# A change to a kernel

A Trainium2 kernel in raw Bass. Each change is traced through the code before it is run; then its result is given, and at the end why.

## The inputs

From the reference program:

~~~python
kernel_name = 'mk_gnn_preln_d4_gnn_r8_85c12c'
~~~

The reference program's inputs, by name, type and shape:

~~~text
x: float32 [6250, 128]
src: int32 [100000]
dst: int32 [100000]
edge_attr_128: float32 [100000, 128]
L0_gnn_W1: float32 [128, 64]
L0_gnn_b1: float32 [64]
L0_gnn_W2: float32 [64, 128]
L0_gnn_b2: float32 [128]
L0_gnn_gamma: float32 [128]
L0_gnn_beta: float32 [128]
L1_gnn_W1: float32 [384, 128]
L1_gnn_b1: float32 [128]
L1_gnn_W2: float32 [128, 128]
L1_gnn_b2: float32 [128]
L1_gnn_U1: float32 [256, 128]
L1_gnn_ub1: float32 [128]
L1_gnn_U2: float32 [128, 128]
L1_gnn_ub2: float32 [128]
L1_gnn_gamma: float32 [128]
L1_gnn_beta: float32 [128]
L2_gnn_W: float32 [128, 128]
L2_gnn_attn: float32 [1, 256]
L3_gnn_weight: float32 [128, 128]
L3_gnn_att: float32 [1, 4, 64]
~~~

## The kernel

This version passes the check below. Parts that the changes do not touch are left out, as marked.

~~~python
from contextlib import ExitStack
import concourse.bass as bass
from concourse import mybir
F32 = mybir.dt.float32
BF16 = mybir.dt.bfloat16
I32 = mybir.dt.int32
ALU = mybir.AluOpType
ACT = mybir.ActivationFunctionType
AX = mybir.AxisListType.X
P = 128
D = 128
N, E = 6250, 100000
BLOCKS = -(-N // P)
NB = 52
# ... lines 15 to 17 left out
LASTBASE = E - P
REST = E - (TILES - 1) * P
CH = -(-TILES // P)
PAIRS = TILES + BLOCKS - 1
HP = PAIRS // 2
R = 10
H = 5
ITERS = PAIRS // R
ROW = 132
# ... lines 27 to 33 left out
SG = -(-SC // R) * R
# ... lines 35 to 43 left out
def repeat(eng, times, body, *tallies, peel=1):
    for k in range(peel):
        before = [t.n for t in tallies]
        body(k)
    start = [t.n for t in tallies]
    per = [n - b for n, b in zip(start, before)]
    with eng.Fori(peel, times) as i:
        for t, k in zip(tallies, per):
            t.lead = (i - peel) * k
        body(i)
    for t, n, k in zip(tallies, start, per):
        t.lead, t.n = 0, n + k * (times - peel)
# ... lines 56 to 62 stand in the diff
               L1_gnn_ub2, L1_gnn_gamma, L1_gnn_beta, L2_gnn_W, L2_gnn_attn, L3_gnn_weight, L3_gnn_att, out):
    with ExitStack() as ctx:
        def sb(name, shape, dt=F32):
            return ctx.enter_context(nc.sbuf_tensor(name, shape, dt))
        def sem(name):
            return ctx.enter_context(nc.semaphore(name))
        def ring(name, n):
            return [sem(f"{name}{k}") for k in range(n)]
        table0 = nc.dram_tensor("table0", [NB * P, D], F32, kind="Internal").ap()
        table1 = nc.dram_tensor("table1", [NB * P, D], F32, kind="Internal").ap()
        table2 = nc.dram_tensor("table2", [NB * P, 130], F32, kind="Internal").ap()
        table3 = nc.dram_tensor("table3", [NB * P, 4], F32, kind="Internal").ap()
        messages = nc.dram_tensor("messages", [E, ROW], F32, kind="Internal").ap()
# ... lines 76 to 81 left out
        ACC = sb("ACC", [P, NB, 130])
        BT = sb("BT", [P, NB, D])
        CT = sb("CT", [P, NB, D])
# ... lines 85 to 89 left out
        iota = sb("iota", [P, PAIRS])
        lane = sb("lane", [P, 1])
        lanes = sb("lanes", [P, CH])
        ident = sb("ident", [P, P])
# ... lines 94 to 96 left out
        dst_rel = sb("dst_rel", [P, PAIRS])
        pay = sb("pay", [P, PAIRS, 2])
        src_idx = sb("src_idx", [P, PAIRS], I32)
        pos_idx = sb("pos_idx", [P, PAIRS], I32)
        regs = sb("regs", [P, PAIRS], I32)
        s_shift = sb("s_shift", [P, PAIRS])
        payS = sb("payS", [P, PAIRS, 2])
        dst_idx = pos_idx
        src_relS = dst_rel
        maskS = src_idx[:, :].bitcast(F32)
        rows = sb("rows", [P, R, ROW])
        mrow = sb("mrow", [P, R, ROW])
        edge = sb("edge", [P, R, D])
# ... lines 110 to 115 stand in the diff
        small = sb("small", [P, 16, NB])
        st = mrow[:, :, :].rearrange("p r f -> p (r f)")[:, 0:NB * 6].rearrange("p (b s) -> p b s", s=6)
        tw = turned[:, :, :, :].rearrange("p a b f -> p (a b f)")
        hT, rT = tw[:, 0:512], tw[:, 512:1024]
# ... lines 120 to 131 stand in the diff
        dstF = accw[:, 2688:3584].rearrange("p (c e) -> p c e", e=P)
        hiT = accw[:, 3584:4480]
# ... lines 134 to 155 left out
        W1abu, W1c = WA[:, 0:3, :], WA[:, 3, :]
# ... lines 157 to 160 left out
        sv, lm, wgt, sc_mx = misc[:, 0:10], misc[:, 10:20], misc[:, 20:30], misc[:, 30:31]
        negm, m_all, fade, m_run, sc_top = misc[:, 31:33], misc[:, 33:35], misc[:, 35:37], misc[:, 37:39], misc[0:1, 39:40]
# ... lines 163 to 165 left out
        scan_idx = pay_flat[:, 0:SG].bitcast(I32)
# ... lines 167 to 170 left out
        g4 = edge[:, :, :].rearrange("p r f -> p (r f)")[:, 0:4 * R].rearrange("p (r f) -> p r f", f=4)
        mrow_flat = mrow[:, :, :].rearrange("p r f -> p (r f)")
        SN = mrow_flat[:, 0:416].rearrange("p (b f) -> p b f", f=8)
# ... lines 174 to 191 left out
        s_dve = sem("s_dve")
# ... lines 193 to 206 left out
        s_hist = sem("s_hist")
        s_ahead = sem("s_ahead")
# ... lines 209 to 215 stand in the diff
        s_diff, s_diffa = sem("s_diff"), sem("s_diffa")
        s_xnew = ring("s_xnew", 4)
# ... lines 218 to 231 stand in the diff
            sem(n) for n in ("s_u1", "s_u1c", "s_u2", "s_zin", "s_zl", "s_z1", "s_u3", "s_u3c", "s_u4", "s_u4c"))
        s_bn, s_bnsum, s_bnsd = sem("s_bn"), sem("s_bnsum"), sem("s_bnsd")
# ... lines 234 to 238 left out
        s_wgt, s_oh2, s_seg2, s_acc2 = (sem(n) for n in ("s_wgt", "s_oh2", "s_seg2", "s_acc2"))
# ... lines 240 to 242 left out
        s_cum, s_cump, s_got3, s_carry, s_carryp = (sem(n) for n in ("s_cum", "s_cump", "s_got3", "s_carry", "s_carryp"))
# ... lines 244 to 253 left out
        def _(sp):
# ... lines 255 to 264 left out
            sp.dma_start(X[0:TAIL, BLOCKS - 1, :], x[(BLOCKS - 1) * P:N, :]).then_inc(s_x, 16)
            sp.wait_ge(s_h[0], NB)
            sp.dma_start(table0.rearrange("(b j) f -> j b f", j=P), Hn[:, :, :]).then_inc(s_tab[0], 16)
            if LAST > 0:
                sp.wait_ge(s_p1a, GROUPS)
# ... lines 270 to 291 stand in the diff
                sp.dma_start(table2.rearrange("(b j) f -> j b f", j=P), ACC[:, :, :]).then_inc(s_tab[2], 16)
                sp.dma_start(score2.rearrange("(b j) -> j b", j=P), small[:, 8, :],
# ... lines 294 to 296 left out
            if LAST > 2:
# ... lines 298 to 307 left out
                sp.dma_start(table3.rearrange("(b j) f -> j b f", j=P), SN[:, :, 0:4]).then_inc(s_tab[3], 16)
# ... lines 309 to 312 left out
                sp.wait_ge(s_filled, 16 * BLOCKS)
# ... lines 314 to 319 left out
            sp.dma_start(out[(BLOCKS - 1) * P:N, :], X[0:TAIL, BLOCKS - 1, :]).then_inc(s_out, 16)
            sp.wait_ge(s_out, 32)
        @block.gpsimd
        def _(pool):
            idx_steps = Tally(pool, s_idx)
            nc.gpsimd.iota(tmpp.bitcast(I32), pattern=[[1, PAIRS]], base=0, channel_multiplier=0).then_inc(s_const, 1)
            nc.gpsimd.iota(count_i[:, :], pattern=[[0, 1]], base=0, channel_multiplier=1).then_inc(s_const, 1)
            nc.gpsimd.memset(X[:, :, :], 0.0).then_inc(s_pad, 1)
            def stage(ring_idx, table, at):
                pool.sem_inc(s_idle, 1)
# ... lines 330 to 345 stand in the diff
                for h in range(2):
                    gather(table0, i, h, src_idx, 0, s_seg0, D)
            repeat(pool, ITERS, sum0, idx_steps)
            if LAST < 1:
                return
            pool.wait_ge(s_tables, 2)
            pool.wait_ge(s_tab[1], 16)
# ... lines 353 to 370 stand in the diff
            if LAST < 2:
                return
            pool.wait_ge(s_tables, 4)
            pool.wait_ge(s_tab[2], 16)
            def attend(i):
                for h in range(2):
                    gather(table2, i, h, dst_idx, 2, s_seg2, 130)
            repeat(pool, ITERS, attend, idx_steps)
            if LAST < 3:
                return
            pool.wait_ge(s_scan, 64)
# ... lines 382 to 388 stand in the diff
                nc.gpsimd.indirect_dma_start(mx_node[:, b, :], None, seg_max[:, :],
                                             bass.IndirectOffsetOnAxis(end_idx[:, b:b + 1], 0)
# ... lines 391 to 403 left out
        def _(pe):
            def turn7(a, order):
                pe.wait_ge(s_ask0, order)
                for c in range(CH):
                    last = nc.tensor.transpose(PS[c // 4][:, c % 4 * P:c % 4 * P + P], a[:, c, :], ident[:, :])
                last.then_inc(s_pe0, 1)
            def count_below(order):
                pe.wait_ge(s_ask0, order)
                for half in range(2):
                    for c in range(CH):
                        last = nc.tensor.matmul(PS[2 + half][:, 0:HP], onesb[:, :], gbf[:, c, half * HP:half * HP + HP],
                                                start=(c == 0), stop=(c == CH - 1))
                last.then_inc(s_pe0, 1)
            def pick(a, order):
                pe.wait_ge(s_ask0, order)
                for half in range(2):
                    for c in range(CH):
                        last = nc.tensor.matmul(PS[2 + half][:, 0:HP], a[:, c, :], sel[:, c, half * HP:half * HP + HP],
                                                start=(c == 0), stop=(c == CH - 1))
                last.then_inc(s_pe0, 1)
# ... lines 424 to 433 left out
            def place(i):
                for q in range(2):
# ... lines 436 to 444 left out
                    for t in range(POSB):
                        last = nc.tensor.matmul(PS[5][:, 0:BLOCKS], onesb[:, :], oh8[q][:, t, :], start=(t == 0),
                                                stop=(t == POSB - 1))
                    last.then_inc(s_ahead, 1)
# ... lines 449 to 452 left out
            def turn_group(a, to):
                for q in range(4):
                    last = nc.tensor.transpose(to[:, q * P:q * P + P], a[:, q * P:q * P + P], ident[:, :])
                return last
            pe.wait_ge(s_w[0], 16 * 6)
            def mlp0(i):
# ... lines 459 to 463 left out
                if not first(i):
                    pe.wait_ge(s_e0c, i)
                for q in range(4):
                    last = nc.tensor.matmul(PS[5][:, q * P:q * P + P], rT[0:65, q * P:q * P + P], W0_2,
# ... lines 468 to 483 stand in the diff
            pe.wait_ge(s_w[1], 16 * 13)
            nc.tensor.transpose(PS[7][:, 0:P], W1_2, ident[:, :]).then_inc(s_fold, 1)
            pe.wait_ge(s_folded, 1)
            nc.tensor.matmul(PS[6][:, 0:D], tw[:, 0:D], U1b, start=True, stop=True)
            nc.tensor.matmul(PS[6][:, D:2 * D], b1_2.to_broadcast([P, P]), U1b, start=True, stop=True
                             ).then_inc(s_fold, 1)
            pe.wait_ge(s_folded, 2)
            def project(k, i, weights, width, used):
# ... lines 492 to 494 left out
                if not first(i):
                    pe.wait_ge(used, i)
                for q in range(4):
                    last = nc.tensor.matmul(PS[2 + q][:, 0:width], hT[:, q * P:q * P + P], weights,
                                            start=True, stop=True)
# ... lines 500 to 530 stand in the diff
                pe.wait_ge(s_put1, i + 1)
                turn_group(group, PS[7]).then_inc(s_u1, 1)
                pe.wait_ge(s_u1c, i + 1)
                for q in range(4):
                    last = nc.tensor.matmul(PS[6][:, q * P:q * P + P], hT[:, q * P:q * P + P], W2U, start=True, stop=True)
                last.then_inc(s_u2, 1)
# ... lines 537 to 539 left out
                for q in range(4):
                    last = nc.tensor.matmul(PS[4][:, q * P:q * P + P], rT[:, q * P:q * P + P], U2w, start=True, stop=True)
                last.then_inc(s_u4, 1)
                pe.wait_ge(s_u4c, i + 1)
            repeat(pe, GROUPS, update)
            for k in range(2):
                pe.wait_ge(s_bn, k + 1)
                nc.tensor.matmul(PS[0][:, 0:D], ones[:, :], lnp[:, 0, :], start=True, stop=True).then_inc(s_bnsum, 1)
# ... lines 548 to 550 left out
            nc.tensor.transpose(PS[7][:, 0:P], WA[:, 0, :], ident[:, :]).then_inc(s_fold2, 1)
            pe.wait_ge(s_folded2, 1)
            nc.tensor.matmul(PS[6][:, 0:2], tw[:, 0:D], WA[:, 3, 0:2], start=True, stop=True).then_inc(s_fold2, 1)
            pe.wait_ge(s_folded2, 2)
            waf = WA[:, :, :].rearrange("p a f -> p (a f)")
            repeat(pe, GROUPS, lambda i: project(2, i, waf[:, 0:130], 130, s_p2c))
            def attend(i):
                for h in range(2):
                    pe.wait_ge(s_mx, 2 * i + h + 1)
                    nc.tensor.transpose(PS[6][0:1, 0:P], sc_mx, ident[:, :]).then_inc(s_mxt, 1)
# ... lines 561 to 568 stand in the diff
            pe.wait_ge(s_folded3, 1)
            repeat(pe, GROUPS, lambda i: project(3, i, waf[:, 0:136], 136, s_p3c))
            pe.wait_ge(s_cum, 1)
            nc.tensor.matmul(PS[6][:, 0:BLOCKS], upto, cnt_dst[:, 0:BLOCKS], start=True, stop=True)
            nc.tensor.matmul(PS[6][:, 64:64 + BLOCKS], ones[:, :], cnt_dst[:, 0:BLOCKS], start=True, stop=True
                             ).then_inc(s_cump, 1)
            for k, w in enumerate((4, 8, 4)):
                pe.wait_ge(s_carry, 2 * k + 1)
                nc.tensor.transpose(PS[5][0:w, 0:P], last_v[:, 0:w], ident[:, :])
                nc.tensor.transpose(PS[5][0:w, P:2 * P], last_c[:, 0:w], ident[:, :]).then_inc(s_carryp, 1)
                pe.wait_ge(s_carry, 2 * k + 2)
                nc.tensor.transpose(PS[5][:, 256:256 + w], carry_row[0:w, 0:P], ident[0:w, 0:w]).then_inc(s_carryp, 1)
        @block.scalar
        def _(act):
            done = Tally(act, s_act)
            def step(ins):
                done(ins)
                done.wait()
            def norm_h(k, after):
# ... lines 588 to 592 left out
                act.sem_inc(s_idleA, 1)
# ... lines 594 to 620 left out
            nc.scalar.activation(ACC[:, :, 0:D], ACC[:, :, 0:D], ACT.Square).then_inc(s_diffa, 1)
# ... lines 622 to 643 left out
            nc.scalar.activation(tw[:, 0:D], PS[7][:, 0:D], ACT.Copy).then_inc(s_folded, 1)
# ... lines 645 to 647 left out
            def project1(i):
                act.wait_ge(s_t, GROUPS * 1 + i + 1)
                nc.scalar.activation(hT, PS[7][:, :], ACT.Copy).then_inc(s_tc, 1)
                act.wait_ge(s_p, i + 1)
                act.sem_inc(s_idleA, 1)
                for q in range(4):
                    last = nc.scalar.activation(Hn[:, bass.ds(4 * i + q, 1), :].rearrange("p a f -> p (a f)"),
                                                PS[2 + q][:, 0:D], ACT.Copy)
                last.then_inc(s_p1a, 1)
            repeat(act, GROUPS, project1)
            def softplus_tail(v):
                o = lnp[:, 0:v.shape[1], :]
# ... lines 660 to 678 stand in the diff
                act.wait_ge(s_zin, i + 1)
                act.sem_inc(s_idleA, 1)
                softplus_tail(CT[:, bass.ds(4 * i, 4), :]).then_inc(s_zl, 1)
                act.wait_ge(s_u3, i + 1)
                nc.scalar.activation(rT, PS[5][:, :], ACT.Copy).then_inc(s_u3c, 1)
            repeat(act, GROUPS, update, done)
            act.wait_ge(s_bn, 3)
            nc.scalar.activation(lnp[:, 1, :], lnp[:, 1, :], ACT.Sqrt).then_inc(s_bnsd, 1)
# ... lines 687 to 694 left out
            nc.scalar.activation(tw[:, 0:D], PS[7][:, 0:D], ACT.Copy).then_inc(s_folded2, 1)
            act.wait_ge(s_fold2, 2)
            nc.scalar.activation(WA[:, 1, 0:2], PS[6][:, 0:2], ACT.Copy).then_inc(s_folded2, 1)
            def project2(i):
                act.wait_ge(s_t, GROUPS * 2 + i + 1)
                nc.scalar.activation(hT, PS[7][:, :], ACT.Copy).then_inc(s_tc, 1)
                act.wait_ge(s_p, GROUPS * 1 + i + 1)
                act.sem_inc(s_idleA, 1)
                for q in range(4):
                    last = nc.scalar.activation(ACC[:, bass.ds(4 * i + q, 1), :].rearrange("p a f -> p (a f)"),
                                                PS[2 + q][:, 0:130], ACT.Copy)
                last.then_inc(s_p2c, 1)
# ... lines 707 to 717 left out
            nc.scalar.activation(BT[:, :, :], BT[:, :, :], ACT.Exp).then_inc(s_fin2a, 1)
# ... lines 719 to 726 left out
            def project3(i):
# ... lines 728 to 731 left out
                for q in range(4):
                    nc.scalar.activation(BT[:, bass.ds(4 * i + q, 1), :].rearrange("p a f -> p (a f)"),
                                         PS[2 + q][:, 0:D], ACT.Copy)
                    last = nc.scalar.activation(SN[:, bass.ds(4 * i + q, 1), :].rearrange("p a f -> p (a f)"),
# ... lines 736 to 741 left out
        def _(dve):
            done = Tally(dve, s_dve)
            def step(ins):
                done(ins)
                done.wait()
# ... lines 747 to 785 left out
            for c in range(CH):
                last = v.tensor_scalar(sel[:, c, :], kpair, lanes[:, c:c + 1], None, ALU.is_equal)
# ... lines 788 to 835 left out
            for half in range(2):
                part = slice(half * HP, half * HP + HP)
# ... lines 838 to 851 left out
            def stats(A, after):
                with dve.Fori(0, GROUPS) as g:
                    for q in range(4):
                        v.bn_stats(st[:, bass.ds(4 * g + q, 1), :].rearrange("p a f -> p (a f)"),
                                   A[:, bass.ds(4 * g + q, 1), :].rearrange("p a f -> p (a f)")).then_inc(s_bns, 1)
# ... lines 857 to 878 left out
            def mlp0(i):
# ... lines 880 to 882 left out
                v.tensor_scalar(BT[:, bass.ds(4 * i, 4), :].rearrange("p a f -> p (a f)"), PS[5][:, :], 0.2, None,
                                ALU.mult).then_inc(s_e0c, 1)
# ... lines 885 to 908 stand in the diff
            step(v.tensor_tensor(ACC[:, :, 0:D], ACC[:, :, 0:D], spread(small[:, 5, :], NB), ALU.mult))
            v.tensor_tensor(ACC[:, :, 0:D], ACC[:, :, 0:D], Hn[:, :, :], ALU.subtract).then_inc(s_diff, 1)
            dve.wait_ge(s_diffa, 1)
            v.tensor_reduce(small[:, 5, :], ACC[:, :, 0:D], AX, ALU.add).then_inc(s_diff, 1)
# ... lines 913 to 928 left out
            def project1(i):
# ... lines 930 to 932 left out
                for q in range(4):
                    at = bass.ds(4 * i + q, 1)
                    v.tensor_tensor(BT[:, at, :].rearrange("p a f -> p (a f)"), PS[2 + q][:, D:2 * D], b1bc, ALU.add)
                    last = v.tensor_tensor(CT[:, at, :].rearrange("p a f -> p (a f)"), PS[2 + q][:, 2 * D:3 * D], ub1bc,
                                           ALU.add)
                last.then_inc(s_p1c, 1)
# ... lines 939 to 981 stand in the diff
                last = v.scalar_tensor_tensor(CT[:, b, :], b2Ubc, cnt_src[:, b:b + 1], CT[:, b, :], ALU.mult, ALU.add)
            last.then_inc(s_node1, 1)
            def update(i):
                put(ACC, i, s_put1, s_u1)
                at = CT[:, bass.ds(4 * i, 4), :].rearrange("p a f -> p (a f)")
                dve.wait_ge(s_u2, i + 1)
                v.tensor_tensor(at, at, PS[6][:, :], ALU.add).then_inc(s_zin, 1)
# ... lines 989 to 1001 left out
            def node_mean(A, order):
                step(v.tensor_scalar(A[:, BLOCKS - 1, :], A[:, BLOCKS - 1, :], real, None, ALU.mult))
                v.tensor_reduce(lnp[:, 0, :], A[:, 0:BLOCKS, :].rearrange("p b f -> p f b"), AX, ALU.add).then_inc(s_bn, 1)
# ... lines 1005 to 1010 left out
            v.tensor_scalar(lnp[:, 1, :], PS[0][:, 0:D], 1.0 / N, EPS, ALU.mult, ALU.add).then_inc(s_bn, 1)
# ... lines 1012 to 1039 left out
            v.memset(ACC[:, :, D], 1.0).then_inc(s_store2, 1)
# ... lines 1041 to 1044 left out
            step(v.memset(ACC[:, :, :], 0.0))
            dve.wait_ge(s_sc2, 32)
            def attend(i):
                for h in range(2):
                    part = slice(h * H, h * H + H)
# ... lines 1050 to 1063 stand in the diff
                    v.tensor_reduce(sc_mx, lm[:, part], AX, ALU.max).then_inc(s_mx, 1)
                    dve.wait_ge(s_mxt, 2 * i + h + 1)
# ... lines 1066 to 1068 left out
                    step(v.tensor_copy(m_all[:, h:h + 1], PS[6][:, 256:257]))
                    v.tensor_scalar(negm[:, h:h + 1], m_all[:, h:h + 1], -1.0, None, ALU.mult).then_inc(s_negm, 1)
# ... lines 1071 to 1088 stand in the diff
            dve.wait_ge(s_fin2a, 1)
            step(v.scalar_tensor_tensor(small[:, 6, :], small[:, 6, :], 9e-15, ACC[:, :, D], ALU.mult, ALU.add))
            step(v.reciprocal(small[:, 6, :], small[:, 6, :]))
            step(v.tensor_tensor(BT[:, :, :], ACC[:, :, 0:D], spread(small[:, 6, :], NB), ALU.mult))
            step(v.tensor_scalar(CT[:, :, :], BT[:, :, :], 0.0, None, ALU.max))
            v.tensor_scalar(BT[:, :, :], BT[:, :, :], 0.0, None, ALU.min).then_inc(s_fin2, 1)
# ... lines 1095 to 1114 left out
            v.tensor_scalar(upto, iota[:, 0:P], lane[:, 0:1], None, ALU.is_ge).then_inc(s_cum, 1)
# ... lines 1116 to 1134 left out
            step(v.tensor_tensor(cont, scan_dst, scan_prev, ALU.is_equal))
            step(v.tensor_scalar(contneg, cont, -1.0, 1e38, ALU.add, ALU.mult))
            step(v.tensor_reduce(all_cont, cont, AX, ALU.min))
            dve.wait_ge(s_p3c, GROUPS)
# ... lines 1139 to 1146 stand in the diff
            dve.wait_ge(s_got3, 2 * (SG // R))
            def segments(to, of, w, factor, whole, op0, op1, start, order):
                for c in range(w):
                    step(v.tensor_tensor_scan(to[:, :, c], factor, of[:, 0:SC, c], start, op0, op1))
                step(v.tensor_copy(last_v[:, 0:w], to[:, SC - 1, :]))
                v.tensor_copy(last_c[:, 0:w], whole.to_broadcast([P, w])).then_inc(s_carry, 1)
# ... lines 1153 to 1166 left out
            dve.wait_ge(s_mxnode, 16 * BLOCKS)
# ... lines 1168 to 1182 left out
            dve.wait_ge(s_sumnode, 16 * BLOCKS)
# ... lines 1184 to 1212 left out
~~~

## The check

Each version is built for the chip and then run in the instruction-level simulator with its race detector on. The run must end, and the outputs must be finite and agree with the reference within bounds. A version can fail by a data race, a semaphore race, a deadlock, NaN or inf, wrong values, a read of memory that it has not written, or a refusal by the build. The simulator fills memory that was never written with NaN and refuses most reads of bytes that still belong to an earlier tile.

## Change 1, to the kernel above

~~~diff
--- before.py
+++ after.py
@@ -56,7 +56,9 @@
 def first(i):
     return isinstance(i, int) and i == 0
 def landed(k, i):
-    return 16 * (ITERS * k + i)
+    return 16 * H * (ITERS * k + i)
+def halves(i):
+    return (((i, 0), None if first(i) else (i - 1, 1)), ((i, 1), (i, 0)))
 LAST = 3
 def gnn_kernel(nc, x, src, dst, edge_attr_128, L0_gnn_W1, L0_gnn_b1, L0_gnn_W2, L0_gnn_b2, L0_gnn_gamma,
                L0_gnn_beta, L1_gnn_W1, L1_gnn_b1, L1_gnn_W2, L1_gnn_b2, L1_gnn_U1, L1_gnn_ub1, L1_gnn_U2,
@@ -110,6 +112,7 @@
         onehot = sb("onehot", [P, R, P])
         turned = sb("turned", [P, H, 2, P])
         lnp = sb("lnp", [P, H, D])
+        key = sb("key", [P, R])
         idxs = sb("idxs", [P, R], I32)
         pidx = sb("pidx", [P, R], I32)
         WA = sb("WA", [P, 14, D])
@@ -120,12 +123,12 @@
         group = edge[:, 0:4, :].rearrange("p a f -> p (a f)")
         zgroup = edge[:, 4:8, :].rearrange("p a f -> p (a f)")
         PS = [ctx.enter_context(nc.psum_tensor(f"PS{k}", [P, 512], F32)) for k in range(8)]
-        def seg_ps(s):
-            return PS[s][:, 0:129]
-        def turn_ps(s):
-            return PS[s][:, 0:256]
-        def pre_ps(s):
-            return PS[2 + s][:, 0:D]
+        def seg_ps(h, q):
+            return PS[2 * h + q // 3][:, 160 * (q % 3):160 * (q % 3) + 129]
+        def turn_ps(q):
+            return PS[q // 2][:, 256 * (q % 2):256 * (q % 2) + 256]
+        def pre_ps(h, q):
+            return PS[3 + 2 * h + q // 4][:, D * (q % 4):D * (q % 4) + D]
         srcL = accw[:, 0:896].bitcast(I32).rearrange("p (c e) -> p c e", e=P)
         dstL = accw[:, 896:1792].bitcast(I32).rearrange("p (c e) -> p c e", e=P)
         srcF = accw[:, 1792:2688].rearrange("p (c e) -> p c e", e=P)
@@ -209,7 +212,7 @@
         s_placed = sem("s_placed")
         s_bns = sem("s_bns")
         s_idx = sem("s_idx")
-        s_row = ring("s_row", R)
+        s_row = ring("s_row", 2)
         s_t, s_tc, s_p = sem("s_t"), sem("s_tc"), sem("s_p")
         s_m0, s_r0, s_e0, s_e0c = (sem(n) for n in ("s_m0", "s_r0", "s_e0", "s_e0c"))
         s_oh0, s_seg0, s_acc0 = sem("s_oh0"), sem("s_seg0"), sem("s_acc0")
@@ -218,14 +221,14 @@
         s_put, s_put1 = sem("s_put"), sem("s_put1")
         s_fold, s_folded = sem("s_fold"), sem("s_folded")
         s_p1a, s_p1c = sem("s_p1a"), sem("s_p1c")
-        s_edge = ring("s_edge", R)
+        s_edge = ring("s_edge", 2)
         s_oh1 = sem("s_oh1")
         s_turn, s_turnedc = sem("s_turn"), sem("s_turnedc")
         s_pre = sem("s_pre")
         s_sum1 = sem("s_sum1")
         s_ln = sem("s_ln")
         s_msg = sem("s_msg")
-        s_sent = ring("s_sent", R)
+        s_sent = ring("s_sent", 2)
         s_oh1s, s_seg1, s_acc1, s_took = (sem(n) for n in ("s_oh1s", "s_seg1", "s_acc1", "s_took"))
         s_node1 = sem("s_node1")
         s_u1, s_u1c, s_u2, s_zin, s_zl, s_z1, s_u3, s_u3c, s_u4, s_u4c = (
@@ -270,22 +273,24 @@
                 sp.dma_start(table1.rearrange("(b j) f -> j b f", j=P), Hn[:, :, :]).then_inc(s_tab[1], 16)
                 sp.wait_ge(s_p1c, GROUPS)
                 def edge_rows(i):
-                    for j in range(R):
-                        at = sp.value_load(regs[32:33, bass.ds(R * i + j, 1)], min_val=0, max_val=LASTBASE)
+                    for h in range(2):
                         if not first(i):
-                            sp.wait_ge(s_turn, R * i - R + j + 1)
-                        sp.dma_start(edge[:, j, :], edge_attr_128[bass.ds(at, P), :]).then_inc(s_edge[j], 16)
+                            sp.wait_ge(s_turn, 2 * i - 1 + h)
+                        for j in range(h * H, h * H + H):
+                            at = sp.value_load(regs[32:33, bass.ds(R * i + j, 1)], min_val=0, max_val=LASTBASE)
+                            sp.dma_start(edge[:, j, :], edge_attr_128[bass.ds(at, P), :]).then_inc(s_edge[h], 16)
                 repeat(sp, ITERS, edge_rows)
-                for j in range(R):
-                    sp.wait_ge(s_sent[j], 16 * ITERS)
+                for h in range(2):
+                    sp.wait_ge(s_sent[h], landed(0, ITERS))
                 sp.wait_ge(s_tables, 3)
                 def message_rows(i):
-                    for j in range(R):
-                        at = sp.value_load(regs[96:97, bass.ds(R * i + j, 1)], min_val=0, max_val=LASTBASE)
+                    for h in range(2):
                         if not first(i):
-                            sp.wait_ge(s_seg1, R * i - R + j + 1)
-                            sp.wait_ge(s_took, 2 * i - 2 + j // H + 1)
-                        sp.dma_start(rows[:, j, :], messages[bass.ds(at, P), :]).then_inc(s_edge[j], 16)
+                            sp.wait_ge(s_seg1, 2 * i - 1 + h)
+                            sp.wait_ge(s_took, 2 * i - 1 + h)
+                        for j in range(h * H, h * H + H):
+                            at = sp.value_load(regs[96:97, bass.ds(R * i + j, 1)], min_val=0, max_val=LASTBASE)
+                            sp.dma_start(rows[:, j, :], messages[bass.ds(at, P), :]).then_inc(s_edge[h], 16)
                 repeat(sp, ITERS, message_rows)
             if LAST > 1:
                 sp.wait_ge(s_store2, 1)
@@ -330,16 +335,15 @@
                 idx_steps(nc.gpsimd.tensor_copy(ring_idx, table[:, bass.ds(at, H)]))
                 idx_steps.wait()
                 pool.sem_inc(s_idle, 1)
-            def gather(table, i, h, idx_table, k, used, width, ring_to=rows, by_half=False):
+            def gather(table, i, h, idx_table, k, used, width, ring_to=rows):
                 if not first(i):
-                    for j in range(h * H, h * H + H):
-                        pool.wait_ge(s_row[j], landed(k, i))
-                    pool.wait_ge(used, 2 * i - 1 + h if by_half else R * i - R + h * H + H)
+                    pool.wait_ge(s_row[h], landed(k, i))
+                    pool.wait_ge(used, 2 * i - 1 + h)
                 stage(idxs[:, h * H:h * H + H], idx_table, R * i + h * H)
                 for j in range(h * H, h * H + H):
                     nc.gpsimd.indirect_dma_start(ring_to[:, j, 0:width], None, table[:, :],
                                                  bass.IndirectOffsetOnAxis(idxs[:, j:j + 1], 0)
-                                                 ).then_inc(s_row[j], 16)
+                                                 ).then_inc(s_row[h], 16)
             pool.wait_ge(s_tables, 1)
             pool.wait_ge(s_tab[0], 16)
             def sum0(i):
@@ -353,18 +357,17 @@
             def scatter(i, h):
                 pool.wait_ge(s_msg, 2 * i + h + 1)
                 if not first(i):
-                    for j in range(h * H, h * H + H):
-                        pool.wait_ge(s_sent[j], 16 * i)
+                    pool.wait_ge(s_sent[h], landed(0, i))
                 stage(pidx[:, h * H:h * H + H], pos_idx, R * i + h * H)
                 for j in range(h * H, h * H + H):
                     nc.gpsimd.indirect_dma_start(messages[:, :], bass.IndirectOffsetOnAxis(pidx[:, j:j + 1], 0),
                                                  mrow[:, j, :], None, bounds_check=E - 1, oob_is_err=False
-                                                 ).then_inc(s_sent[j], 16)
+                                                 ).then_inc(s_sent[h], 16)
             def edges(i):
-                gather(table1, i, 0, src_idx, 1, s_sum1, D)
+                gather(table1, i, 0, src_idx, 1, s_msg, D)
                 if not first(i):
                     scatter(i - 1, 1)
-                gather(table1, i, 1, src_idx, 1, s_sum1, D)
+                gather(table1, i, 1, src_idx, 1, s_msg, D)
                 scatter(i, 0)
             repeat(pool, ITERS, edges, idx_steps, peel=2)
             scatter(ITERS - 1, 1)
@@ -382,7 +385,7 @@
             pool.wait_ge(s_tab[3], 16)
             def scores(i):
                 for h in range(2):
-                    gather(table3, i, h, scan_idx, 3, s_got3, 4, g4, by_half=True)
+                    gather(table3, i, h, scan_idx, 3, s_got3, 4, g4)
             repeat(pool, SG // R, scores, idx_steps)
             pool.wait_ge(s_segmax, 16)
             for b in range(BLOCKS):
@@ -468,16 +471,18 @@
                                             start=True, stop=True)
                 last.then_inc(s_e0, 1)
             repeat(pe, GROUPS, mlp0)
-            def segment(i, j, oh_ready, row_ready, row_count, used, done, src_rows):
-                pe.wait_ge(oh_ready, R * i + j + 1)
-                pe.wait_ge(row_ready[j], row_count)
-                if not (first(i) and j < H):
-                    pe.wait_ge(used, R * i + j + 1 - H)
-                nc.tensor.matmul(seg_ps(j % H), onehot[:, j, :], src_rows[:, j, 0:129], start=True, stop=True
-                                 ).then_inc(done, 1)
+            def segment(i, h, oh_ready, row_ready, row_count, used, done):
+                pe.wait_ge(oh_ready, 2 * i + h + 1)
+                pe.wait_ge(row_ready[h], row_count)
+                if not first(i):
+                    pe.wait_ge(used, 2 * i - 1 + h)
+                for q in range(H):
+                    last = nc.tensor.matmul(seg_ps(h, q), onehot[:, h * H + q, :], rows[:, h * H + q, 0:129],
+                                            start=True, stop=True)
+                last.then_inc(done, 1)
             def sum0(i):
-                for j in range(R):
-                    segment(i, j, s_oh0, s_row, landed(0, i + 1), s_acc0, s_seg0, rows)
+                for h in range(2):
+                    segment(i, h, s_oh0, s_row, landed(0, i + 1), s_acc0, s_seg0)
             repeat(pe, ITERS, sum0)
             if LAST < 1:
                 return
@@ -500,31 +505,31 @@
                 last.then_inc(s_p, 1)
             repeat(pe, GROUPS, lambda i: project(1, i, W1abu.rearrange("p a f -> p (a f)"), 3 * D, s_p1c))
             def edges(i):
-                blocks = {}
-                def combine(j):
-                    s = j % H
-                    pe.wait_ge(s_turnedc, R * i + j + 1)
-                    if not (first(i) and j < H):
-                        pe.wait_ge(s_sum1, R * i + j + 1 - H)
-                    nc.tensor.matmul(pre_ps(s), turned[:, s, 1, :], W1c, start=True, stop=False)
-                    nc.tensor.matmul(pre_ps(s), turned[:, s, 0, :], BT[:, bass.ds(blocks[j], 1), :].rearrange("p a f -> p (a f)"),
-                                     start=False, stop=True).then_inc(s_pre, 1)
-                for h in range(2):
-                    for j in range(h * H, h * H + H):
-                        blocks[j] = pe.value_load(regs[0:1, bass.ds(R * i + j, 1)], min_val=0, max_val=BLOCKS - 1)
-                        pe.wait_ge(s_oh1, R * i + j + 1)
-                        pe.wait_ge(s_edge[j], 16 * i + 16)
-                        if not (first(i) and j < 2):
-                            pe.wait_ge(s_turnedc, R * i + j - 1)
-                        nc.tensor.transpose(turn_ps(j % 2)[:, 0:P], onehot[:, j, :], ident[:, :])
-                        nc.tensor.transpose(turn_ps(j % 2)[:, P:2 * P], edge[:, j, :], ident[:, :]
-                                            ).then_inc(s_turn, 1)
-                    for j in range(h * H, h * H + H):
-                        combine(j)
+                for (_, h), before in halves(i):
+                    _, blocks = nc.values_load_multi_w_load_instructions(
+                        regs[0:1, bass.ds(R * i + h * H, H)], engines=[mybir.EngineType.PE], min_val=0,
+                        max_val=BLOCKS - 1)
+                    pe.wait_ge(s_oh1, 2 * i + h + 1)
+                    pe.wait_ge(s_edge[h], landed(0, i + 1))
+                    if before:
+                        pe.wait_ge(s_turnedc, 2 * i + h)
+                    for q in range(H):
+                        nc.tensor.transpose(turn_ps(q)[:, 0:P], onehot[:, h * H + q, :], ident[:, :])
+                        last = nc.tensor.transpose(turn_ps(q)[:, P:2 * P], edge[:, h * H + q, :], ident[:, :])
+                    last.then_inc(s_turn, 1)
+                    pe.wait_ge(s_turnedc, 2 * i + h + 1)
+                    if not first(i):
+                        pe.wait_ge(s_sum1, 2 * i - 1 + h)
+                    for q in range(H):
+                        nc.tensor.matmul(pre_ps(h, q), turned[:, q, 1, :], W1c, start=True, stop=False)
+                        last = nc.tensor.matmul(pre_ps(h, q), turned[:, q, 0, :],
+                                                BT[:, bass.ds(blocks[q], 1), :].rearrange("p a f -> p (a f)"),
+                                                start=False, stop=True)
+                    last.then_inc(s_pre, 1)
             repeat(pe, ITERS, edges)
             def sum1(i):
-                for j in range(R):
-                    segment(i, j, s_oh1s, s_edge, landed(1, i + 1), s_acc1, s_seg1, rows)
+                for h in range(2):
+                    segment(i, h, s_oh1s, s_edge, landed(1, i + 1), s_acc1, s_seg1)
             repeat(pe, ITERS, sum1)
             pe.wait_ge(s_node1, 1)
             def update(i):
@@ -561,8 +566,7 @@
                     pe.wait_ge(s_mnew, 2 * i + h + 1)
                     nc.tensor.matmul(PS[6][:, 256:257], ones[0:1, :], m_run[0:1, h:h + 1], start=True, stop=True
                                      ).then_inc(s_mbc, 1)
-                    for j in range(h * H, h * H + H):
-                        segment(i, j, s_oh2, s_row, landed(2, i + 1), s_acc2, s_seg2, rows)
+                    segment(i, h, s_oh2, s_row, landed(2, i + 1), s_acc2, s_seg2)
             repeat(pe, ITERS, attend)
             if LAST < 3:
                 return
@@ -660,19 +664,21 @@
                 step(nc.scalar.activation(o, v, ACT.Abs))
                 step(nc.scalar.activation(o, o, ACT.Exp, scale=-1.0))
                 return nc.scalar.activation(o, o, ACT.Ln, bias=1.0)
+            nc.scalar.preload_act_table_set("natural_log_exp_and_others")
             def edges(i):
                 for h in range(2):
-                    for j in range(h * H, h * H + H):
-                        act.wait_ge(s_turn, R * i + j + 1)
-                        if not (first(i) and j < H):
-                            act.wait_ge(s_pre, R * i + j + 1 - H)
-                        nc.scalar.activation(turned[:, j % H, :, :].rearrange("p a f -> p (a f)"), turn_ps(j % 2),
-                                             ACT.Copy).then_inc(s_turnedc, 1)
-                    act.wait_ge(s_sum1, R * i + h * H + H)
+                    act.wait_ge(s_turn, 2 * i + h + 1)
+                    if not (first(i) and h == 0):
+                        act.wait_ge(s_pre, 2 * i + h)
+                    for bank, n in enumerate((512, 512, 256)):
+                        last = nc.scalar.activation(tw[:, 512 * bank:512 * bank + n], PS[bank][:, 0:n], ACT.Copy)
+                    last.then_inc(s_turnedc, 1)
+                    act.wait_ge(s_sum1, 2 * i + h + 1)
                     if not (first(i) and h == 0):
                         act.wait_ge(s_msg, 2 * i + h)
                     softplus_tail(rows[:, h * H:h * H + H, 0:D]).then_inc(s_ln, 1)
             repeat(act, ITERS, edges, done)
+            nc.scalar.preload_act_table_set("natural_log_exp_and_others")
             def update(i):
                 act.wait_ge(s_u1, i + 1)
                 nc.scalar.activation(hT, PS[7][:, :], ACT.Copy).then_inc(s_u1c, 1)
@@ -885,24 +891,30 @@
             repeat(dve, GROUPS, mlp0)
             v.memset(rows[:, :, D:ROW], 1.0)
             step(v.memset(ACC[:, :, :], 0.0))
+            def block_numbers(i, h, reg_row):
+                return nc.values_load_multi_w_load_instructions(
+                    regs[reg_row:reg_row + 1, bass.ds(R * i + h * H, H)], engines=[mybir.EngineType.DVE],
+                    min_val=0, max_val=BLOCKS - 1)[1]
             def sum_blocks(i, h, seg, acc, reg_row):
-                for j in range(h * H, h * H + H):
-                    b = dve.value_load(regs[reg_row:reg_row + 1, bass.ds(R * i + j, 1)], min_val=0, max_val=BLOCKS - 1)
-                    to = ACC[:, bass.ds(b, 1), 0:129].rearrange("p a f -> p (a f)")
-                    dve.wait_ge(seg, R * i + j + 1)
-                    v.tensor_tensor(to, to, seg_ps(j % H), ALU.add).then_inc(acc, 1)
-                    dve.wait_ge(acc, R * i + j + 1)
-            def one_hots(i, h, used, ready):
-                for j in range(h * H, h * H + H):
-                    if not first(i):
-                        dve.wait_ge(used, R * i - R + j + 1)
-                    v.tensor_scalar(onehot[:, j, :], iota[:, 0:P], dst_rel[:, bass.ds(R * i + j, 1)], None,
-                                    ALU.is_equal).then_inc(ready, 1)
+                blocks = block_numbers(i, h, reg_row)
+                dve.wait_ge(seg, 2 * i + h + 1)
+                for q in range(H):
+                    to = ACC[:, bass.ds(blocks[q], 1), 0:129].rearrange("p a f -> p (a f)")
+                    last = v.tensor_tensor(to, to, seg_ps(h, q), ALU.add)
+                    if q < H - 1:
+                        step(last)
+                last.then_inc(acc, 1)
+                dve.wait_ge(acc, 2 * i + h + 1)
+            def one_hots(h, keys, ready):
+                v.tensor_tensor(onehot[:, h * H:h * H + H, :], iota[:, 0:P].unsqueeze(1).to_broadcast([P, H, P]),
+                                keys.unsqueeze(2).to_broadcast([P, H, P]), ALU.is_equal).then_inc(ready, 1)
             def sum0(i):
-                for h in range(2):
-                    one_hots(i, h, s_seg0, s_oh0)
-                    sum_blocks(i, h, s_seg0, s_acc0, 0)
-            repeat(dve, ITERS, sum0)
+                for (_, h), before in halves(i):
+                    one_hots(h, dst_rel[:, bass.ds(R * i + h * H, H)], s_oh0)
+                    if before:
+                        sum_blocks(*before, s_seg0, s_acc0, 0)
+            repeat(dve, ITERS, sum0, done, peel=2)
+            sum_blocks(ITERS - 1, 1, s_seg0, s_acc0, 0)
             step(v.tensor_copy(cnt_dst, ACC[:, :, D]))
             step(v.tensor_scalar(small[:, 5, :], cnt_dst, 1.0, None, ALU.max))
             step(v.reciprocal(small[:, 5, :], small[:, 5, :]))
@@ -939,43 +951,46 @@
             repeat(dve, GROUPS, project1)
             step(v.memset(mrow[:, :, D:ROW], 1.0))
             def edges(i):
-                for h in range(2):
-                    for j in range(h * H, h * H + H):
-                        if not first(i):
-                            dve.wait_ge(s_turn, R * i - R + j + 1)
-                        v.tensor_scalar(onehot[:, j, :], iota[:, 0:P], dst_rel[:, bass.ds(R * i + j, 1)], None,
-                                        ALU.is_equal).then_inc(s_oh1, 1)
-                    for j in range(h * H, h * H + H):
-                        dve.wait_ge(s_row[j], landed(1, i + 1))
-                        dve.wait_ge(s_pre, R * i + j + 1)
-                        v.tensor_tensor(rows[:, j, 0:D], rows[:, j, 0:D], pre_ps(j % H), ALU.add).then_inc(s_sum1, 1)
+                for (_, h), before in halves(i):
                     part = slice(h * H, h * H + H)
-                    if not first(i):
-                        for j in range(h * H, h * H + H):
-                            dve.wait_ge(s_sent[j], 16 * i)
-                    v.tensor_scalar(mrow[:, part, D + 1:D + 3], pay[:, bass.ds(R * i + h * H, H), :], 1.0, None, ALU.mult)
-                    dve.wait_ge(s_sum1, R * i + h * H + H)
-                    dve.wait_ge(s_ln, 2 * i + h + 1)
-                    v.scalar_tensor_tensor(mrow[:, part, 0:D], rows[:, part, 0:D], 0.0, lnp[:, :, :], ALU.max, ALU.add
-                                           ).then_inc(s_msg, 1)
+                    if before:
+                        one_hots(h, dst_rel[:, bass.ds(R * i + h * H, H)], s_oh1)
+                        messages_of(*before)
+                    dve.wait_ge(s_row[h], landed(1, i + 1))
+                    dve.wait_ge(s_pre, 2 * i + h + 1)
+                    v.tensor_tensor(rows[:, h * H:h * H + 4, 0:D], rows[:, h * H:h * H + 4, 0:D],
+                                    PS[3 + 2 * h][:, :].rearrange("p (q f) -> p q f", f=D), ALU.add)
+                    v.tensor_tensor(rows[:, h * H + 4, 0:D], rows[:, h * H + 4, 0:D], pre_ps(h, 4), ALU.add
+                                    ).then_inc(s_sum1, 1)
+            def messages_of(i, h):
+                part = slice(h * H, h * H + H)
+                if not first(i):
+                    dve.wait_ge(s_sent[h], landed(0, i))
+                v.tensor_scalar(mrow[:, part, D + 1:D + 3], pay[:, bass.ds(R * i + h * H, H), :], 1.0, None, ALU.mult)
+                dve.wait_ge(s_sum1, 2 * i + h + 1)
+                dve.wait_ge(s_ln, 2 * i + h + 1)
+                v.scalar_tensor_tensor(mrow[:, part, 0:D], rows[:, part, 0:D], 0.0, lnp[:, :, :], ALU.max, ALU.add
+                                       ).then_inc(s_msg, 1)
+            one_hots(0, dst_rel[:, 0:H], s_oh1)
             repeat(dve, ITERS, edges)
-            for j in range(R):
-                dve.wait_ge(s_row[j], landed(1, ITERS))
+            messages_of(ITERS - 1, 1)
             dve.wait_ge(s_msg, 2 * ITERS)
             step(v.memset(ACC[:, :, :], 0.0))
             v.memset(small[:, 14, 0:1], 0.0).then_inc(s_tables, 1)
             def sum1(i):
-                for h in range(2):
-                    for j in range(h * H, h * H + H):
-                        if not first(i):
-                            dve.wait_ge(s_seg1, R * i - R + j + 1)
-                        dve.wait_ge(s_edge[j], landed(1, i + 1))
-                        v.tensor_scalar(onehot[:, j, :], iota[:, 0:P], s_shift[:, bass.ds(R * i + j, 1)],
-                                        rows[:, j, D + 2:D + 3], ALU.add, ALU.is_equal).then_inc(s_oh1s, 1)
-                    v.tensor_scalar(payS[:, bass.ds(R * i + h * H, H), :], rows[:, h * H:h * H + H, D + 1:D + 3], 1.0,
+                for (_, h), before in halves(i):
+                    part = slice(h * H, h * H + H)
+                    dve.wait_ge(s_edge[h], landed(1, i + 1))
+                    v.tensor_tensor(key[:, part], rows[:, part, D + 2], s_shift[:, bass.ds(R * i + h * H, H)],
+                                    ALU.subtract)
+                    v.tensor_scalar(payS[:, bass.ds(R * i + h * H, H), :], rows[:, part, D + 1:D + 3], 1.0,
                                     None, ALU.mult).then_inc(s_took, 1)
-                    sum_blocks(i, h, s_seg1, s_acc1, 64)
-            repeat(dve, ITERS, sum1)
+                    dve.wait_ge(s_took, 2 * i + h + 1)
+                    one_hots(h, key[:, part], s_oh1s)
+                    if before:
+                        sum_blocks(*before, s_seg1, s_acc1, 64)
+            repeat(dve, ITERS, sum1, done, peel=2)
+            sum_blocks(ITERS - 1, 1, s_seg1, s_acc1, 64)
             cnt_src = small[:, 8, :]
             step(v.tensor_copy(cnt_src, ACC[:, :, D]))
             for b in range(NB):
@@ -1050,14 +1065,11 @@
                     blocks = {}
                     for j in range(h * H, h * H + H):
                         blocks[j] = dve.value_load(regs[64:65, bass.ds(R * i + j, 1)], min_val=0, max_val=BLOCKS - 1)
-                        if not first(i):
-                            dve.wait_ge(s_seg2, R * i - R + j + 1)
                         done(v.scalar_tensor_tensor(onehot[:, j, :], iota[:, 0:P], src_relS[:, bass.ds(R * i + j, 1)],
                                                     BT[:, bass.ds(blocks[j], 1), :].rearrange("p a f -> p (a f)"),
                                                     ALU.is_equal, ALU.mult, accum_out=sv[:, j:j + 1]))
                     done.wait()
-                    for j in range(h * H, h * H + H):
-                        dve.wait_ge(s_row[j], landed(2, i + 1))
+                    dve.wait_ge(s_row[h], landed(2, i + 1))
                     step(v.tensor_tensor(sv[:, part], sv[:, part], rows[:, part, D + 1], ALU.add))
                     step(v.scalar_tensor_tensor(lm[:, part], sv[:, part], 0.2, sv[:, part], ALU.mult, ALU.max))
                     step(v.tensor_tensor(lm[:, part], lm[:, part], maskS[:, bass.ds(R * i + h * H, H)], ALU.add))
@@ -1071,18 +1083,20 @@
                     dve.wait_ge(s_negm, 2 * i + h + 1)
                     dve.wait_ge(s_wgt, 2 * i + h + 1)
                     for j in range(h * H, h * H + H):
-                        v.tensor_scalar(onehot[:, j, :], iota[:, 0:P], src_relS[:, bass.ds(R * i + j, 1)],
-                                        wgt[:, j:j + 1], ALU.is_equal, ALU.mult).then_inc(s_oh2, 1)
+                        last = v.tensor_scalar(onehot[:, j, :], iota[:, 0:P], src_relS[:, bass.ds(R * i + j, 1)],
+                                               wgt[:, j:j + 1], ALU.is_equal, ALU.mult)
+                    last.then_inc(s_oh2, 1)
                     for j in range(h * H, h * H + H):
                         to = ACC[:, bass.ds(blocks[j], 1), 0:129].rearrange("p a f -> p (a f)")
-                        dve.wait_ge(s_seg2, R * i + j + 1)
                         if j == h * H:
-                            v.scalar_tensor_tensor(to, to, fade[:, h:h + 1], seg_ps(j % H), ALU.mult, ALU.add
-                                                   ).then_inc(s_acc2, 1)
+                            dve.wait_ge(s_seg2, 2 * i + h + 1)
+                        if j == h * H:
+                            last = v.scalar_tensor_tensor(to, to, fade[:, h:h + 1], seg_ps(h, 0), ALU.mult, ALU.add)
                         else:
-                            v.tensor_tensor(to, to, seg_ps(j % H), ALU.add).then_inc(s_acc2, 1)
+                            last = v.tensor_tensor(to, to, seg_ps(h, j - h * H), ALU.add)
+                        step(last)
                         step(v.tensor_scalar(m_block[:, bass.ds(blocks[j], 1)], m_all[:, h:h + 1], 1.0, None, ALU.mult))
-                        dve.wait_ge(s_acc2, R * i + j + 1)
+                    v.sem_inc(s_acc2, 1)
             repeat(dve, ITERS, attend, done)
             step(v.tensor_scalar(small[:, 6, :], m_block, -1.0, m_all[:, 1:2], ALU.mult, ALU.add))
             v.tensor_scalar(small[:, 6, :], small[:, 6, :], 87.0, 0.0, ALU.min, ALU.max).then_inc(s_fin2, 1)
@@ -1139,8 +1153,7 @@
             step(v.memset(mrow_flat[:, 416:1248], 0.0))
             def take(i):
                 for h in range(2):
-                    for j in range(h * H, h * H + H):
-                        dve.wait_ge(s_row[j], landed(3, i + 1))
+                    dve.wait_ge(s_row[h], landed(3, i + 1))
                     v.tensor_scalar(SI[:, bass.ds(R * i + h * H, H), :], g4[:, h * H:h * H + H, :], 1.0, None, ALU.mult
                                     ).then_inc(s_got3, 1)
             repeat(dve, SG // R, take)
~~~

### Trace

1. The diff in order.
 - `landed` gains a factor H; `halves(i)` pairs each half with the one before it.
 - `key` [P, R] F32 is new.
 - `seg_ps`, `turn_ps` and `pre_ps` are remapped over PS0 to PS6.
 - `s_row`, `s_edge` and `s_sent` shrink to 2 semaphores each.
 - SP `edge_rows` and `message_rows` wait per half.
 - Pool `gather` and `scatter` wait per half; `edges` passes `s_msg` instead of `s_sum1`.
 - PE `segment` and `edges` work per half, with a multi-register load.
 - ACT `edges` copies three banks per half; two table preloads are added.
 - DVE `sum_blocks`, `one_hots`, `sum0`, `edges`, `messages_of` and `sum1` are skewed by a half; `attend` and `take` are adapted.

2. Constants: TILES = 782, BLOCKS = 49, PAIRS = 830, R = 10, H = 5, ITERS = 83. A half issues 5 DMAs x 16 = 80. `landed(0,1)` = 80, `landed(0,83)` = 6640, `landed(1,1)` = 6720. These match the per-half totals.

3. Can five DMAs on one semaphore let a wait pass early? The Trainium skill's DMA page warns that completions of a later DMA can fill the count for an earlier one. Each wait here asks for the whole sum of all issued halves, and the next five are gated: `pool.wait_ge(s_row[h], landed(k, i))` in `gather`, `pool.wait_ge(s_sent[h], landed(0, i))` in `scatter`. For `s_edge`, SP waits for `s_turn` or `s_seg1`, which PE raises only after its own `s_edge[h]` wait, and for `s_took`, which DVE raises after its wait. Between the two loops SP waits for `s_sent[h]` at 6640, behind all `s_msg`. No partial count can satisfy a wait.

4. PSUM of `segment`. Half 0 uses PS0 and PS1, half 1 PS2 and PS3; the columns are 0:129, 160:289 and 320:449, all below 512. PE at (i,h) waits `used >= 2*i-1+h`, exactly the count of (i-1,h): (1,0) needs 1, (1,1) needs 2, (82,1) needs 164. DVE reads the other half's banks meanwhile. Every matmul is a finished group with `start=True`, so clearing the bank's bits loses nothing.

5. DVE `sum0`. Trip 0: one_hots(0), one_hots(1), sum(0,0). Trip 1: one_hots(0), sum(0,1), one_hots(1), sum(1,0). Is a one-hot overwritten while PE reads it? Before (1,0), sum(0,0) waited `seg >= 1`; before (1,1), sum(0,1) waited 2. The last trip ends with sum(82,0), and the line after the loop does (82,1). The tally: trip 0 has 4 steps, trip 1 has 8, and each later trip has 8. `peel=2` takes `per` from trip 1, so `done` is right. If two pairs share an ACC block, `step(last)` orders the read after the write.

6. PE and ACT in `edges`. Turn banks are PS0 (q 0,1), PS1 (q 2,3) and PS2 (q 4). ACT copies 512, 512 and 256 columns to `tw` at 0, 512 and 1024, which is `turned[:, q]` at 256q. PE rewrites them after `s_turnedc >= 2*i+h`, the preceding half. ACT rewrites `turned` after `s_pre >= 2*i+h`. The pre banks are PS3/PS4 and PS5/PS6, rewritten after `s_sum1 >= 2*i-1+h`. The second matmul of each q follows its first at once, before the next `start=True` clears the bank's bits.
 Was PS2 still being read by ACT in `project1`? PE first waits for `s_edge`, and SP issues those only after table1's block, under `s_p1a` and `s_p1c`. Lines 265 to 269 show the `sp.wait_ge(s_p1a, GROUPS)`. That orders it.

7. DVE `edges`. The first one-hot is made before the loop, so trip 0 skips it under `if before`. Trip 0: sum(0,0), one_hots(1), messages_of(0,0), sum(0,1). Trip 1: one_hots(0), messages_of(0,1), sum(1,0), and so on. one_hots(i,0) follows `s_pre >= 2i-1`, which is after the transposes of (i-1,0); one_hots(i,1) follows `s_pre >= 2i`. `messages_of(i-1, 1)` with symbolic i = 1 waits for `s_sent[1] >= 0`, which is harmless as nothing was sent yet. (82,1) is handled after the loop. The 4-row add reads the whole bank as [4,128], the fifth row comes from `pre_ps(h, 4)`.

8. Does the skew deadlock with Pool? Pool trip i: gather(i,0) needs `s_msg >= 2i-1`, from DVE trip i-1. scatter(i-1,1) needs 2i, which DVE gives before its row wait of (i,0). gather(i,1) needs 2i. scatter(i,0) needs 2i+1; DVE's messages_of(i,0) needs `s_sent[0] >= 80i`, sent in Pool trip i-1, and `s_ln >= 2i+1`. ACT for that needs `s_sum1 >= 2i+1` and `s_msg >= 2i`; both are earlier. DVE issues one_hots(i,1) before messages_of(i,0), so PE is fed. No cycle. Waiting for `s_msg` also covers ACT's and DVE's reads of `rows`, since `s_msg` follows `s_ln`.

9. `sum1`. Formerly iota + shift == rows[D+2]; now iota == rows[D+2] - shift, the same for small integers. `key` is written by an instruction with no increment; the payS instruction behind it raises `s_took`, and DVE waits for that before reading `key`. The skill's VectorE page says the stale same-engine read is removed by a semaphore or by one intervening op; both are here. SP reloads rows (i,h) after `s_seg1` and `s_took` at 2i-1+h, so neither PE nor DVE still reads. DVE makes one_hots(i,0) before sum(i-1,1), while sum(i-1,0) in the previous trip had waited for the matmuls of that half. `peel=2` gives 8 steps per trip again. (82,1) follows the loop.

10. `attend`. The removed `s_seg2` wait before the one-hot write is replaced by this half's previous `dve.wait_ge(s_seg2, 2 * i + h + 1)`. `s_oh2` rises on the fifth write. `v.sem_inc(s_acc2, 1)` runs on the sequencer; the skill warns that such an increment is no completion signal, but each ACC add is under `step(last)` with a wait, so it is closed. PS6 is outside the segment banks. `take` waits at `landed(3, i+1)`, which is in line with `gather`.

11. Operands. A one-hot has two SBUF inputs starting at partition 0, three dims, legal on VectorE. The ACT copies read PSUM and write SBUF F32. `key` adds 40 bytes per partition; the total cannot be formed from the printed lines. Abs, Exp and Ln keep their code; the preload names a set that holds exp and ln. How the multi-register load and the preload build is not printed, and nothing shown speaks against them.

12. Weighing: no fault was followed to an end. The riskiest new access is the reuse of `rows` by Pool's next gather under the skew; `pool.wait_ge(used, 2 * i - 1 + h)` with `s_msg` closes it. Next is `key`, closed by `dve.wait_ge(s_took, 2 * i + h + 1)`. What remains is build behaviour of the new calls and the tight SBUF. The forecast is a pass.

Verdict before the run: it passes the check (chance of passing: 83 in 100).

### Result

The version passed the check.

## Why change 1 passed

A near version failed with a data race:

~~~text
RaceCondition: Single-core race (core 0)
READ(ACC) without proper synchronization with prior op WRITE(ACC) which is DVE instruction #814, but this READ is only synchronized with DVE instructions through #811.
Prior Instruction I-4112 : DVE TensorTensor out=[dt.float32@ACC_set:R[DVE_tmp_4117][[6760, 128], [1, 129]]] in=[dt.float32@ACC_set:R[DVE_tmp_4117][[6760, 128], [1, 129]], dt.float32@PS2_set+160:[[512, 128], [1, 129]]] op=AluOpType.add  update:S[s_dve]++1
[cut]
~~~

From that version to this one:

~~~diff
--- before.py
+++ after.py
@@ -914,5 +914,5 @@
                     if before:
                         sum_blocks(*before, s_seg0, s_acc0, 0)
-            repeat(dve, ITERS, sum0, done)
+            repeat(dve, ITERS, sum0, done, peel=2)
             sum_blocks(ITERS - 1, 1, s_seg0, s_acc0, 0)
             step(v.tensor_copy(cnt_dst, ACC[:, :, D]))
@@ -990,5 +990,5 @@
                     if before:
                         sum_blocks(*before, s_seg1, s_acc1, 64)
-            repeat(dve, ITERS, sum1, done)
+            repeat(dve, ITERS, sum1, done, peel=2)
             sum_blocks(ITERS - 1, 1, s_seg1, s_acc1, 64)
             cnt_src = small[:, 8, :]
~~~

The easiest place to break is the step count of the skewed loops. `repeat` takes `per` from the last peeled trip and sets `t.lead = (i - peel) * k`; this rule comes from the code. Through `halves`, trip 0 of `sum0` calls `sum_blocks` once, which makes 4 `step` calls (`if q < H - 1`). Every later trip calls it twice and makes 8. With `peel=2` the count comes from trip 1, so `k` is 8 and each `done.wait()` covers the add just issued. `sum1` has the same shape and the same `peel=2`.

The near version differs only in those two arguments. With the default `peel=1`, `k` is 4. Counted from the start of the loop, the first step of trip 2 is increment 13, but the wait asks for 9, which is already met.

Two pairs may name the same ACC block through the loaded registers, so the next add's read then has nothing ordering it after the previous write. The message fits: instruction #814 is an add into ACC from `PS2_set+160`, which is `seg_ps(1, 1)`, with `update:S[s_dve]++1`, and the read is synchronized only through #811. Whether it arose in `sum0` or `sum1` is not named. The trip number is likely, from the arithmetic.

The trace in hindsight. The forecast was right. Step 5 decided it: it counted 4 steps in trip 0 and 8 in trips 1 and later, and took `per` from trip 1 because of `peel=2`. Step 9 repeated that for `sum1`. The near version's run confirms that this count matters. Step 12 ranked the reuse of `rows` and then `key` as riskiest, and did not list the tally. Step 9 rested on a guess that the compared values are small integers, and step 11 left the SBUF total, the multi-register load and the preloads open. The passing run settles that the build accepts them and that the values agree in the simulator. Chip behaviour is not run.

To carry over. When a loop is skewed so that its first trip does less work, check that the trip from which a helper measures semaphore increments does the same number as every later trip.
